# A change to a kernel

A Trainium2 kernel in raw Bass. Each change is traced through the code before it is run; then its result is given, and at the end why.

## The inputs

From the reference program:

~~~python
kernel_name = 'mk_adaln_ffn_d1_seqx_r8_919c57'
~~~

The reference program's inputs, by name, type and shape:

~~~text
x: float32 [16, 128, 128]
fside_Bx1x1024x16_0: float32 [16, 1, 128, 16]
cond_1024: float32 [16, 128]
L0_cond_W: float32 [128, 128]
L0_cond_fc_bias: float32 [128]
L0_ffn_gate_w: float32 [16, 128]
L0_ffn_up_w: float32 [16, 512, 128]
L0_ffn_up_b: float32 [16, 512]
L0_ffn_gw: float32 [16, 512, 128]
L0_ffn_gb: float32 [16, 512]
L0_ffn_down_w: float32 [16, 128, 512]
L0_ffn_down_b: float32 [16, 128]
L0_ffn_sh_gate_w: float32 [256, 128]
L0_ffn_sh_up_w: float32 [256, 128]
L0_ffn_sh_down_w: float32 [128, 256]
~~~

## The kernel

This version passes the check below.

~~~python
from contextlib import ExitStack
import concourse.bass as bass
from concourse import mybir
ALU = mybir.AluOpType
ACT = mybir.ActivationFunctionType
AX_X = mybir.AxisListType.X
F32 = mybir.dt.float32
BF16 = mybir.dt.bfloat16
I32 = mybir.dt.int32
F32R = mybir.dt.float32r
P = 128
B = 16
T = B * P
R = 16
E = 16
CAP = T * 2 // E
CT = CAP // P
F = 512
FC = F // P
SH = 256
SC = SH // P
K = P // E
CH = T // K
HB = CH // P
ROW = P + E
UPPER = [4.0 ** (6 - n) for n in range(7)]
LOWER = [4.0 ** (7 - n) / 65536 for n in range(8)]
STEPS = len(UPPER) + len(LOWER)
C_WT, C_COND, C_FCB = 0, 128, 144
C_FIRST = C_FCB + 1
C_GATE, C_ID, C_J, C_UNIT = C_FIRST, C_FIRST + 240, C_FIRST + 368, C_FIRST + 370
C_NEXT = C_UNIT + 3 * STEPS
C_N = C_NEXT + 3 * STEPS
WARM = 8
IN_STEPS, OUT_STEPS = range(0, 14), range(2, STEPS)
LOWER_STEPS = range(3, 7)
SLOTS = B - len(OUT_STEPS)
GATE_AT = P - E
B_ONES, B_HALF, B_LOW, B_IOTA = 0, P, 2 * P, 3 * P
B_BLK = B_IOTA + P * B
B_NEG = B_BLK + E * B
B_N = B_NEG + E * B
S_G, S_U, S_D = 0, SH, 2 * SH
S_N = 3 * SH
G_G, G_U, G_GB, G_UB = 0, F, 2 * F, 2 * F + FC
G_N = 2 * F + 2 * FC
def moe_program(nc, xT, fsT, cf, cb, shw, wgu, wd, down_b, out):
    ctx = ExitStack()
    with ctx:
        def sb(name, shape, dt=F32):
            return ctx.enter_context(nc.sbuf_tensor(name, shape, dt))
        def sem(name):
            return ctx.enter_context(nc.semaphore(name))
        table = nc.dram_tensor("h_and_scores", (T, ROW), F32, kind="Internal").ap()
        xT_sb = sb("xT_sb", [P, B, P])
        fsT_sb = sb("fsT_sb", [R, B, P])
        cf_sb = sb("cf_sb", [P, C_N])
        cb_sb = sb("cb_sb", [P, B_N], BF16)
        sh_sb = sb("sh_sb", [P, S_N])
        db_sb = sb("db_sb", [P, E, P])
        wgu_sb = [sb(f"wgu{i}", [P, G_N]) for i in range(4)]
        wd_sb = [sb(f"wd{i}", [P, FC, P]) for i in range(2)]
        biasT = sb("biasT", [P, B])
        weff = sb("weff", [P, B, P])
        hT = sb("hT", [P, T])
        hrow = sb("hrow", [P, B, ROW])
        score = sb("score", [P, CH])
        cand = sb("cand", [P, 3])
        place = sb("place", [P, 1])
        place4 = sb("place4", [P, 1])
        passed = sb("passed", [P, 3])
        coarse = sb("coarse", [P, CH], mybir.dt.uint16)
        fine = sb("fine", [P, CH])
        signs = sb("signs", [P, CH])
        low_half = sb("low_half", [P, CH])
        hits = sb("hits", [P, 2, CH], BF16)
        cnt = sb("cnt", [P, 3], BF16)
        warm = sb("warm", [P, P], BF16)
        spare = sb("spare", [P, 2])
        rank_cnt = sb("rank_cnt", [P, 3], BF16)
        above = sb("above", [P, CH])
        equal = sb("equal", [P, CH])
        zeros = sb("zeros", [P, CH])
        ranks = sb("ranks", [P, 2, CH])
        slot = sb("slot", [P, CH])
        second = sb("second", [P, E, B])
        row_of = sb("row_of", [P, E, B], BF16)
        parts = sb("parts", [P, CT, 4, E, B], BF16)
        sh_silu = [sb(f"sh_silu{i}", [P, SH]) for i in range(2)]
        sh_up = [sb(f"sh_up{i}", [P, SH]) for i in range(2)]
        sh_act = [sb(f"sh_act{i}", [P, SH]) for i in range(2)]
        first = sb("first", [P, B, P])
        onehot = [sb(f"onehot{i}", [P, P, B], BF16) for i in range(2)]
        parts_of = [sb(f"parts_of{i}", [P, CT * 4, B], BF16) for i in range(2)]
        idx_g = [sb(f"idx_g{i}", [P, CT], I32) for i in range(4)]
        idx_s = [sb(f"idx_s{i}", [P, CT], I32) for i in range(2)]
        rows = [sb(f"rows{i}", [P, CT, ROW]) for i in range(4)]
        weight = [sb(f"weight{i}", [P, CT]) for i in range(4)]
        x_hi = [sb(f"x_hi{i}", [P, CAP], F32R) for i in range(2)]
        x_lo = [sb(f"x_lo{i}", [P, CAP], F32R) for i in range(2)]
        w_hi = [sb(f"w_hi{i}", [P, 2 * F], F32R) for i in range(2)]
        w_lo = [sb(f"w_lo{i}", [P, 2 * F], F32R) for i in range(2)]
        silu = sb("silu", [P, FC, CAP])
        act_sb = [sb(f"act{i}", [P, FC, CAP]) for i in range(2)]
        y_raw = sb("y_raw", [P, CT, P])
        y_sb = [sb(f"y{i}", [P, CT, P]) for i in range(2)]
        down_banks = ctx.enter_context(nc.psum_tensor("down_banks", [P, CT, 512], F32))
        bank = [None if i in (1, 2) else ctx.enter_context(nc.psum_tensor(f"bank{i}", [P, 512], F32))
                for i in range(8)]
        bank[1:3] = down_banks[:, 0, :], down_banks[:, 1, :]
        WT = cf_sb[:, C_WT:C_WT + P]
        ident = cf_sb[:, C_ID:C_ID + P]
        token, token_neg = cf_sb[:, C_J:C_J + 1], cf_sb[:, C_J + 1:C_J + 2]
        ones = cb_sb[:, B_ONES:B_ONES + P]
        half = cb_sb[:, B_HALF:B_HALF + P]
        halves = score[:].bitcast(mybir.dt.uint16).rearrange("p (c two) -> p c two", two=2)
        lower = cb_sb[:, B_LOW:B_LOW + P]
        iota = cb_sb[:, B_IOTA:B_IOTA + P * B].rearrange("p (m b) -> p m b", b=B)
        block_neg = cb_sb[:, B_NEG:B_NEG + E * B].rearrange("p (e b) -> p e b", e=E)
        block_at = cb_sb[:, B_BLK:B_BLK + E * B].rearrange("p (e b) -> p e b", b=B)
        ld_fs, ld_wt, ld_cf, ld_cb, warm_ready = (
            sem("ld_fs"), sem("ld_wt"), sem("ld_cf"), sem("ld_cb"), sem("warm_ready"))
        ld_x = [sem(f"ld_x{g}") for g in range(4)]
        ld_sh, ld_db = sem("ld_sh"), sem("ld_db")
        ld_wgu = [sem(f"ld_wgu{i}") for i in range(4)]
        ld_wd = [sem(f"ld_wd{i}") for i in range(2)]
        bias_ready, lowrank_ready, weff_ready = sem("bias_ready"), sem("lowrank_ready"), sem("weff_ready")
        y_ready, h_ready, hrow_T, hrow_ready = sem("y_ready"), sem("h_ready"), sem("hrow_T"), sem("hrow_ready")
        logits_ready, score_ready, scoreT, hscore_ready = (
            sem("logits_ready"), sem("score_ready"), sem("scoreT"), sem("hscore_ready"))
        counted, counted_act, summed, cand_ready, fine_ready, low_ready, coarse_ready = (
            sem("counted"), sem("counted_act"), sem("summed"), sem("cand_ready"), sem("fine_ready"), sem("low_ready"),
            sem("coarse_ready"))
        sh_gu, sh_up_ready, sh_act_ready, sh_down, first_ready = (
            sem("sh_gu"), sem("sh_up_ready"), sem("sh_act_ready"), sem("sh_down"), sem("first_ready"))
        rank_counted, offs_ready, slot_ready, slotT, chain = (
            sem("rank_counted"), sem("offs_ready"), sem("slot_ready"), sem("slotT"), sem("chain"))
        parts_ready, pool_turn, second_ready = sem("parts_ready"), sem("pool_turn"), sem("second_ready")
        act_turn = sem("act_turn")
        table_done = [sem(f"table_done{i}") for i in range(2)]
        first_done = [sem(f"first_done{i}") for i in range(2)]
        onehot_ready, idx_summed, idx_ready = sem("onehot_ready"), sem("idx_summed"), sem("idx_ready")
        gathered = [sem(f"gathered{i}") for i in range(4)]
        idx_kept, parts_of_ready = sem("idx_kept"), sem("parts_of_ready")
        scattered = [sem(f"scattered{i}") for i in range(2)]
        xin_T, x_hi_ready, x_lo_ready = sem("xin_T"), sem("x_hi_ready"), sem("x_lo_ready")
        w_hi_ready, w_lo_ready = sem("w_hi_ready"), sem("w_lo_ready")
        gu_ready, silu_ready, act_ready = sem("gu_ready"), sem("silu_ready"), sem("act_ready")
        down_ready, y_read, y_done = sem("down_ready"), sem("y_read"), sem("y_done")
        def loads(s, e, slots=2):
            return e // slots * s + s
        UNROLL = 4
        TURNS = (E - 4) // UNROLL
        sh_bank = [bank[1], bank[7]]
        def shared_behind(n, finish, start):
            if n in OUT_STEPS:
                finish(OUT_STEPS.index(n))
            if n in IN_STEPS:
                start(IN_STEPS.index(n))
        def shared_slot(n, finish, start):
            if len(OUT_STEPS) + n < B:
                finish(len(OUT_STEPS) + n)
            if len(IN_STEPS) + n < B:
                start(len(IN_STEPS) + n)
        block = ctx.enter_context(nc.Block())
        @block.sync
        def _(sp):
            sp.dma_start(fsT_sb[:], fsT).then_inc(ld_fs, 16)
            for g in range(4):
                sp.dma_start(xT_sb[:, 4 * g:4 * g + 4, :], xT[:, 4 * g:4 * g + 4, :]).then_inc(ld_x[g], 16)
            sp.dma_start(cf_sb[:, C_FIRST:], cf[:, C_FIRST:]).then_inc(ld_cf, 16)
            sp.dma_start(cb_sb[:], cb).then_inc(ld_cb, 16)
            sp.dma_start(sh_sb[:], shw).then_inc(ld_sh, 16)
            for e in range(2):
                sp.dma_start(wgu_sb[e][:], wgu[e]).then_inc(ld_wgu[e], 16)
                sp.dma_start(wd_sb[e][:], wd[e]).then_inc(ld_wd[e], 16)
            for e in range(2, 4):
                sp.dma_start(wgu_sb[e][:], wgu[e]).then_inc(ld_wgu[e], 16)
            sp.dma_start(db_sb[:], down_b.partition_broadcast(P)).then_inc(ld_db, 16)
            sp.wait_ge(hrow_ready, 4)
            sp.wait_ge(hscore_ready, 1)
            trows = table.rearrange("(b p) c -> p b c", p=P)
            for n in range(2):
                sp.dma_start(trows[:, 8 * n:8 * n + 8, :], hrow[:, 8 * n:8 * n + 8, :]).then_inc(table_done[n], 16)
            orows = out.rearrange("b p c -> p b c")
            for n in range(2):
                sp.wait_ge(first_ready, 8 * n + 8)
                sp.dma_start(orows[:, 8 * n:8 * n + 8, :], first[:, 8 * n:8 * n + 8, :]).then_inc(first_done[n], 16)
            def load_gu(e, p):
                sp.wait_ge(act_ready, e * FC - 3 * FC)
                sp.dma_start(wgu_sb[p][:], wgu[bass.ds(e, 1)].rearrange("o p c -> (o p) c")).then_inc(ld_wgu[p], 16)
            def load_d(e, p):
                sp.wait_ge(down_ready, e - 1)
                sp.dma_start(wd_sb[p][:], wd[bass.ds(e, 1)].rearrange("o p c d -> (o p) c d")).then_inc(ld_wd[p], 16)
            with sp.Fori(0, TURNS) as i:
                for u in range(UNROLL):
                    load_gu(i * UNROLL + (4 + u), u)
                    load_d(i * UNROLL + (2 + u), u % 2)
            for e in range(E - 2, E):
                load_d(e, e % 2)
            for s in scattered:
                sp.wait_ge(s, 16 * CT * E // 2)
        @block.tensor
        def _(pe):
            def keep_warm(n, to=bank[7]):
                for _ in range(n):
                    pe.matmul(to[:, :], nc.const_aps.tensor(1.0, [P, P], BF16),
                              nc.const_aps.tensor(1.0, [P, 512], BF16), start=True, stop=True)
            keep_warm(WARM)
            def low_rank(g):
                for n in range(4):
                    f = fsT_sb[:, 4 * g + n, :]
                    mm = pe.matmul(bank[g][:, n * P:(n + 1) * P], f, f, start=True, stop=True)
                mm.then_inc(lowrank_ready, 1)
                keep_warm(1)
            def project(g):
                pe.wait_ge(weff_ready, g + 1)
                pe.wait_ge(ld_x[g], 16)
                for n in range(4):
                    mm = pe.matmul(bank[4 + g][:, n * P:(n + 1) * P], weff[:, 4 * g + n, :],
                                   xT_sb[:, 4 * g + n, :], start=True, stop=True)
                mm.then_inc(y_ready, 1)
            def logits(g):
                for k in range(g * 4 // HB, (g + 1) * 4 // HB):
                    pe.wait_ge(h_ready, max(HB * (k + 1), 4))
                    at = C_GATE + GATE_AT - E * k
                    mm = pe.matmul(bank[4][:, 0:CH], cf_sb[:, at:at + P], hT[:, k * CH:(k + 1) * CH],
                                   start=(k == 0), stop=(k == K - 1))
                if g == 3:
                    mm.then_inc(logits_ready, 1)
            def h_rows(g):
                for b in range(4 * g, 4 * g + 4):
                    tr = pe.transpose(bank[g][:, b % 4 * P:(b % 4 + 1) * P], hT[:, b * P:(b + 1) * P], ident)
                tr.then_inc(hrow_T, 1)
            pe.wait_ge(ld_fs, 16)
            low_rank(0)
            low_rank(1)
            project(0)
            low_rank(2)
            project(1)
            low_rank(3)
            project(2)
            pe.wait_ge(ld_cf, 16)
            logits(0)
            project(3)
            h_rows(0)
            logits(1)
            h_rows(1)
            logits(2)
            logits(3)
            h_rows(2)
            h_rows(3)
            def shared_in(t):
                if t > 1:
                    pe.wait_ge(sh_up_ready, t - 1)
                for c in range(2 * SC):
                    mm = pe.matmul(sh_bank[t % 2][:, c * P:(c + 1) * P], sh_sb[:, c * P:(c + 1) * P],
                                   hT[:, t * P:(t + 1) * P], start=True, stop=True)
                mm.then_inc(sh_gu, 1)
            def shared_out(t):
                if t:
                    pe.wait_ge(first_ready, t)
                pe.matmul(bank[2][:, 0:P], xT_sb[:, t, :], ident, start=True, stop=False)
                pe.wait_ge(sh_act_ready, t + 1)
                for c in range(SC):
                    mm = pe.matmul(bank[2][:, 0:P], sh_act[t % 2][:, c * P:(c + 1) * P],
                                   sh_sb[:, S_D + c * P:S_D + (c + 1) * P], start=False, stop=(c == SC - 1))
                mm.then_inc(sh_down, 1)
            def sum_counts(n):
                pe.wait_ge(counted, n + 1)
                pe.matmul(bank[0][:, 0:2], ones, cnt[:, 0:2], start=True, stop=True)
                pe.wait_ge(counted_act, n + 1)
                pe.matmul(bank[0][:, 2:3], half, cnt[:, 2:3], start=True, stop=True).then_inc(summed, 1)
            pe.wait_ge(ld_cb, 16)
            pe.wait_ge(ld_sh, 16)
            pe.wait_ge(hrow_ready, 3)
            keep_warm(4)
            pe.wait_ge(score_ready, 1)
            for h in range(HB):
                tr = pe.transpose(bank[5][:, h * P:(h + 1) * P], score[:, h * P:(h + 1) * P], ident)
            tr.then_inc(scoreT, 1)
            keep_warm(5)
            for n in range(STEPS):
                sum_counts(n)
                shared_behind(n, shared_out, shared_in)
            slot_n = iter(range(SLOTS))
            def shared_next():
                shared_slot(next(slot_n), shared_out, shared_in)
            pe.wait_ge(rank_counted, 1)
            pe.matmul(bank[0][:, 8:10], lower, rank_cnt[:, 1:3], start=True, stop=False)
            pe.matmul(bank[0][:, 8:10], ones, rank_cnt[:, 0:2], start=False, stop=True).then_inc(offs_ready, 1)
            shared_next()
            pe.wait_ge(slot_ready, 1)
            for h in range(HB):
                tr = pe.transpose(bank[3][:, h * P:(h + 1) * P], slot[:, h * P:(h + 1) * P], ident)
            tr.then_inc(slotT, 1)
            keep_warm(6, bank[6])
            def sum_indices(e, p, ahead):
                pe.wait_ge(onehot_ready, e + 1)
                pe.wait_ge(parts_of_ready, e + 1)
                if ahead:
                    pe.wait_ge(idx_ready, e)
                for b in range(B):
                    mm = pe.matmul(bank[0][:, 0:4 * CT], onehot[p][:, :, b],
                                   parts_of[p][:, :, b],
                                   start=(b == 0), stop=(b == B - 1))
                mm.then_inc(idx_summed, 1)
            def transpose_rows(e, slot, ahead):
                pe.wait_ge(gathered[slot], loads(16 * CT, e, 4))
                if ahead:
                    pe.wait_ge(x_lo_ready, e)
                for c in range(CT):
                    tr = pe.transpose(bank[3][:, c * P:(c + 1) * P], rows[slot][:, c, 0:P], ident)
                tr.then_inc(xin_T, 1)
            def gate_up(e, p, ahead):
                pe.wait_ge(x_lo_ready, e + 1)
                pe.wait_ge(w_lo_ready, e * 2 + 2)
                for f in range(FC):
                    if ahead:
                        pe.wait_ge(act_ready, e * FC + (f + 1 - FC))
                    for n in range(2):
                        w = slice(n * F + f * P, n * F + (f + 1) * P)
                        to = bank[4 + f][:, n * CAP:(n + 1) * CAP]
                        pe.matmul(to, w_hi[p][:, w], x_hi[p][:], start=True, stop=False)
                        pe.matmul(to, w_hi[p][:, w], x_lo[p][:], start=False, stop=False)
                        mm = pe.matmul(to, w_lo[p][:, w], x_hi[p][:], start=False, stop=True)
                    mm.then_inc(gu_ready, 1)
            def down(e, p, ahead, by_tile=False):
                pe.wait_ge(ld_wd[p], loads(16, e))
                if ahead:
                    pe.wait_ge(y_read, e)
                for f in range(FC):
                    pe.wait_ge(act_ready, e * FC + (f + 1))
                    for c in range(CT):
                        mm = pe.matmul(down_banks[:, c, 0:P], act_sb[p][:, f, c * P:(c + 1) * P],
                                       wd_sb[p][:, f, :], start=(f == 0), stop=(f == FC - 1))
                        if by_tile and f == FC - 1:
                            mm.then_inc(down_ready, 1)
                if not by_tile:
                    mm.then_inc(down_ready, 1)
            def expert(e, p, next_slot):
                transpose_rows(e + 1, next_slot, True)
                gate_up(e, p, True)
                sum_indices(e + 3, 1 - p, True)
                down(e, p, True)
            sum_indices(0, 0, False)
            shared_next()
            keep_warm(2, bank[6])
            sum_indices(1, 1, True)
            shared_next()
            keep_warm(4, bank[6])
            sum_indices(2, 0, True)
            keep_warm(4, bank[6])
            transpose_rows(0, 0, False)
            pe.wait_ge(sh_up_ready, B)
            gate_up(0, 0, False)
            transpose_rows(1, 1, True)
            sum_indices(3, 1, True)
            pe.wait_ge(first_ready, B)
            down(0, 0, False)
            with pe.Fori(0, TURNS) as i:
                for u in range(UNROLL):
                    expert(i * UNROLL + (1 + u), (1 + u) % 2, (2 + u) % 4)
            for e in range(E - 3, E):
                if e + 1 < E:
                    transpose_rows(e + 1, (e + 1) % 4, True)
                gate_up(e, e % 2, True)
                down(e, e % 2, True, e == E - 1)
        @block.scalar
        def _(act):
            act.dma_start(cf_sb[:, 0:C_FIRST], cf[:, 0:C_FIRST]).then_inc(ld_wt, 16)
            act.wait_ge(warm_ready, 1)
            act.activation(spare[:, 0:1], warm[:, 0:1], ACT.Gelu)
            act.wait_ge(bias_ready, 1)
            for b in range(B):
                if b % 4 == 0:
                    act.wait_ge(y_ready, b // 4 + 1)
                act.activation(hT[:, b * P:(b + 1) * P], bank[4 + b // 4][:, b % 4 * P:(b % 4 + 1) * P],
                               ACT.Gelu, bias=biasT[:, b:b + 1]).then_inc(h_ready, 1)
            def upper_weights(e, n, p, slot, ahead):
                if n == 0:
                    act.wait_ge(ld_wgu[slot], loads(16, e, 4))
                    if ahead:
                        act.wait_ge(gu_ready, e * FC - FC)
                act.activation(w_hi[p][:, n * F:(n + 1) * F], wgu_sb[slot][:, n * F:(n + 1) * F], ACT.Copy
                               ).then_inc(w_hi_ready, 1)
            for n in range(2):
                upper_weights(0, n, 0, 0, False)
            act.wait_ge(logits_ready, 1)
            act.activation(score[:], bank[4][:, 0:CH], ACT.Sigmoid).then_inc(score_ready, 1)
            act.wait_ge(score_ready, 1)
            def second_part():
                act.wait_ge(second_ready, 1)
                act.activation(parts[:, 1, 2], second[:], ACT.Copy, scale=token).then_inc(parts_ready, 1)
                act.activation(parts[:, 0, 2], second[:], ACT.Copy, scale=token_neg).then_inc(parts_ready, 1)
            def count_third(n):
                act.wait_ge(cand_ready, n + 1)
                if n:
                    act.wait_ge(summed, n)
                if n == 1:
                    act.wait_ge(coarse_ready, 1)
                if n == len(UPPER):
                    act.wait_ge(fine_ready, 1)
                with nc.allow_low_precision(reason="integers up to 256"):
                    data = (coarse[:] if n else halves[:, :, 1]) if n < len(UPPER) else fine[:]
                    act.activation(signs[:], data, ACT.Sign,
                                   bias=cand[:, 2:3], accum_out=cnt[:, 2:3]).then_inc(counted_act, 1)
            def shared_read(t):
                act.wait_ge(sh_gu, t + 1)
                if t > 1:
                    act.wait_ge(sh_act_ready, t - 1)
                act.activation(sh_silu[t % 2][:], sh_bank[t % 2][:, 0:SH], ACT.Silu)
                act.activation(sh_up[t % 2][:], sh_bank[t % 2][:, SH:2 * SH], ACT.Copy).then_inc(sh_up_ready, 1)
            def shared_y(t):
                act.wait_ge(sh_down, t + 1)
                act.activation(first[:, t, :], bank[2][:, 0:P], ACT.Copy).then_inc(first_ready, 1)
            count_third(0)
            act.activation(coarse[:], halves[:, :, 1], ACT.Copy).then_inc(coarse_ready, 1)
            act.activation(spare[:, 1:2], warm[:, 0:1], ACT.Silu)
            act.activation(low_half[:], halves[:, :, 0], ACT.Copy, scale=1.0 / 65536).then_inc(low_ready, 1)
            for n in range(1, STEPS):
                count_third(n)
                shared_behind(n - 1, shared_y, shared_read)
                if n == 1:
                    act.wait_ge(scoreT, 1)
                    act.activation(hrow[:, :, P:ROW].rearrange("p (k h) e -> p h k e", h=HB),
                                   bank[5][:, 0:CH].rearrange("p (h k e) -> p h k e", h=HB, k=K), ACT.Copy
                                   ).then_inc(hscore_ready, 1)
            def copy_parts(e, p, ahead):
                if ahead:
                    act.wait_ge(idx_summed, e - 1)
                    act.sem_inc(act_turn, 1)
                act.activation(parts_of[p][:], parts[:, :, :, bass.ds(e, 1), :].rearrange(
                    "p n q o b -> p (n q o) b"), ACT.Copy).then_inc(parts_of_ready, 1)
            shared_behind(STEPS - 1, shared_y, shared_read)
            for n in range(2):
                upper_weights(1, n, 1, 1, False)
            for n in range(SLOTS):
                if n == 1:
                    second_part()
                    act.wait_ge(parts_ready, 6)
                    copy_parts(0, 0, False)
                    copy_parts(1, 1, False)
                shared_slot(n, shared_y, shared_read)
            copy_parts(2, 0, True)
            def read_rows(e, p, slot, ahead):
                act.wait_ge(gathered[slot], loads(16 * CT, e, 4))
                act.activation(weight[slot][:],
                               rows[slot][:, :, bass.ds(P + e, 1)].rearrange("p c o -> p (c o)"), ACT.Copy)
                act.wait_ge(xin_T, e + 1)
                if ahead:
                    act.wait_ge(gu_ready, e * FC - FC)
                act.activation(x_hi[p][:], bank[3][:, 0:CAP], ACT.Copy).then_inc(x_hi_ready, 1)
            def silus(e, p, slot, ahead):
                for f in range(FC):
                    act.wait_ge(gu_ready, e * FC + (f + 1))
                    if ahead:
                        act.wait_ge(act_ready, e * FC + (f + 1 - FC))
                    act.activation(silu[:, f, :], bank[4 + f][:, 0:CAP], ACT.Silu,
                                   bias=wgu_sb[slot][:, G_GB + f:G_GB + f + 1]).then_inc(silu_ready, 1)
            def keep_indices(e, p, slot):
                act.wait_ge(idx_ready, e + 1)
                act.wait_ge(scattered[p], e // 2 * (16 * CT))
                act.activation(idx_s[p][:], idx_g[slot][:], ACT.Copy).then_inc(idx_kept, 1)
            def scaled(e, p, slot):
                act.wait_ge(y_read, e + 1)
                for c in range(CT):
                    y = act.activation(y_sb[p][:, c, :], y_raw[:, c, :], ACT.Copy,
                                       scale=weight[slot][:, c:c + 1])
                y.then_inc(y_done, 1)
            read_rows(0, 0, 0, False)
            silus(0, 0, 0, False)
            copy_parts(3, 1, True)
            read_rows(1, 1, 1, False)
            keep_indices(0, 0, 0)
            upper_weights(2, 0, 0, 2, True)
            read_rows(2, 0, 2, True)
            scaled(0, 0, 0)
            with act.Fori(0, TURNS) as i:
                for u in range(UNROLL):
                    e = i * UNROLL + (1 + u)
                    copy_parts(e + 3, u % 2, True)
                    silus(e, 1 - u % 2, (1 + u) % 4, True)
                    keep_indices(e, 1 - u % 2, (1 + u) % 4)
                    upper_weights(e + 1, 1, u % 2, (2 + u) % 4, True)
                    upper_weights(e + 2, 0, 1 - u % 2, (3 + u) % 4, True)
                    read_rows(e + 2, 1 - u % 2, (3 + u) % 4, True)
                    scaled(e, 1 - u % 2, (1 + u) % 4)
            for e in range(E - 3, E):
                silus(e, e % 2, e % 4, True)
                keep_indices(e, e % 2, e % 4)
                if e + 1 < E:
                    upper_weights(e + 1, 1, (e + 1) % 2, (e + 1) % 4, True)
                if e + 2 < E:
                    upper_weights(e + 2, 0, e % 2, (e + 2) % 4, True)
                    read_rows(e + 2, e % 2, (e + 2) % 4, True)
                if e + 1 < E:
                    scaled(e, e % 2, e % 4)
            for c in range(CT):
                act.wait_ge(y_read, E + c)
                act.activation(y_sb[1][:, c, :], y_raw[:, c, :], ACT.Copy, scale=weight[3][:, c:c + 1]
                               ).then_inc(y_done, 1)
        @block.gpsimd
        def _(pool):
            def shared_mul(t, p, ahead):
                pool.wait_ge(sh_up_ready, t + 1)
                if ahead:
                    pool.wait_ge(sh_down, t - 1)
                pool.tensor_tensor(sh_act[p][:], sh_silu[p][:], sh_up[p][:], ALU.mult).then_inc(sh_act_ready, 1)
            pool.memset(parts[:, 1, 0:2], 0.0)
            pool.wait_ge(ld_cb, 16)
            pool.tensor_copy(parts[:, 0, 1], block_at).then_inc(parts_ready, 1)
            for t in range(2):
                shared_mul(t, t, False)
            with pool.Fori(1, len(IN_STEPS) // 2) as i:
                for u in range(2):
                    shared_mul(i * 2 + u, u, True)
            pool.wait_ge(second_ready, 1)
            pool.tensor_tensor(parts[:, 1, 3], second[:], block_at, ALU.mult).then_inc(parts_ready, 1)
            pool.tensor_tensor(parts[:, 0, 3], second[:], block_neg, ALU.mult).then_inc(parts_ready, 1)
            shared_mul(B - 2, 0, True)
            def gather(e, slot, ahead):
                pool.wait_ge(idx_ready, e + 1)
                if ahead:
                    pool.wait_ge(x_hi_ready, e - 3)
                pool.sem_inc(pool_turn, 1)
                for c in range(CT):
                    pool.indirect_dma_start(rows[slot][:, c, :], None, table,
                                            bass.IndirectOffsetOnAxis(ap=idx_g[slot][:, c:c + 1], axis=0)
                                            ).then_inc(gathered[slot], 16)
            def add_rows(p, c):
                pool.indirect_dma_start(out.rearrange("b p c -> (b p) c"),
                                        bass.IndirectOffsetOnAxis(ap=idx_s[p][:, c:c + 1], axis=0),
                                        y_sb[p][:, c, :], None, compute_op=ALU.add).then_inc(scattered[p], 16)
            def scatter(e, p):
                pool.wait_ge(y_done, e + 1)
                pool.wait_ge(scattered[1 - p], (e + 1) // 2 * (16 * CT))
                pool.sem_inc(pool_turn, 1)
                for c in range(CT):
                    add_rows(p, c)
            for n in range(2):
                pool.wait_ge(table_done[n], 16)
            gather(0, 0, False)
            shared_mul(B - 1, 1, True)
            gather(1, 1, False)
            gather(2, 2, False)
            gather(3, 3, False)
            for n in range(2):
                pool.wait_ge(first_done[n], 16)
            scatter(0, 0)
            with pool.Fori(0, TURNS) as i:
                for u in range(UNROLL):
                    gather(i * UNROLL + (4 + u), u, True)
                    scatter(i * UNROLL + (1 + u), (1 + u) % 2)
            for e in range(E - 3, E - 1):
                scatter(e, e % 2)
            pool.wait_ge(scattered[0], E // 2 * (16 * CT))
            for c in range(CT):
                pool.wait_ge(y_done, E + c)
                add_rows(1, c)
        @block.vector
        def _(dve):
            linked = [0]
            def link(ins):
                linked[0] += 1
                ins.then_inc(chain, 1)
                dve.wait_ge(chain, linked[0])
            dve.memset(warm[:], 0.0).then_inc(warm_ready, 1)
            dve.memset(zeros[:], 0.0)
            dve.memset(rank_cnt[:], 0.0)
            dve.wait_ge(ld_wt, 16)
            dve.tensor_scalar(biasT[:], cf_sb[:, C_COND:C_COND + B], cf_sb[:, C_FCB:C_FCB + 1], None, ALU.add
                              ).then_inc(bias_ready, 1)
            for g in range(4):
                dve.wait_ge(lowrank_ready, g + 1)
                dve.scalar_tensor_tensor(weff[:, 4 * g:4 * g + 4, :],
                                         bank[g][:, :].rearrange("p (b o) -> p b o", b=4), 1.0 / (P * R),
                                         WT[:, None, :].broadcast_to([P, 4, P]), ALU.mult, ALU.add
                                         ).then_inc(weff_ready, 1)
            for g in range(4):
                dve.wait_ge(hrow_T, g + 1)
                dve.tensor_copy(hrow[:, 4 * g:4 * g + 4, 0:P], bank[g][:, :].rearrange("p (b o) -> p b o", b=4)
                                ).then_inc(hrow_ready, 1)
            def lower_weights(e, n, p, slot):
                dve.wait_ge(w_hi_ready, e * 2 + (n + 1))
                dve.tensor_tensor(w_lo[p][:, n * F:(n + 1) * F], wgu_sb[slot][:, n * F:(n + 1) * F],
                                  w_hi[p][:, n * F:(n + 1) * F], ALU.subtract).then_inc(w_lo_ready, 1)
            dve.wait_ge(ld_cf, 16)
            link(dve.tensor_copy(cand[:], cf_sb[:, C_NEXT:C_NEXT + 3]))
            dve.engine_nop().then_inc(cand_ready, 1)
            dve.wait_ge(ld_cb, 16)
            dve.tensor_scalar(parts[:, 0, 0], block_at, 0.0, token, ALU.mult, ALU.add).then_inc(parts_ready, 1)
            dve.wait_ge(score_ready, 1)
            for n in range(STEPS):
                upper = n < len(UPPER)
                data = (coarse[:] if n else halves[:, :, 1]) if upper else fine[:]
                first_step = n in (0, len(UPPER))
                last_step = n in (len(UPPER) - 1, STEPS - 1)
                if n == 1:
                    dve.wait_ge(coarse_ready, 1)
                for j in range(2):
                    c = dve.tensor_scalar(hits[:, j, :], data, cand[:, j:j + 1], -CH / 2, ALU.is_ge, ALU.add,
                                          accum_out=cnt[:, j:j + 1])
                c.then_inc(counted, 1)
                if not first_step:
                    link(dve.tensor_scalar(place4[:], place[:], 4.0, None, ALU.mult))
                if n in LOWER_STEPS:
                    m = LOWER_STEPS.index(n)
                    w = slice(m * F // 2, (m + 1) * F // 2)
                    dve.wait_ge(w_hi_ready, m // 2 + 1)
                    part = dve.tensor_tensor(w_lo[0][:, w], wgu_sb[0][:, w], w_hi[0][:, w], ALU.subtract)
                    if m % 2:
                        part.then_inc(w_lo_ready, 1)
                dve.wait_ge(summed, n + 1)
                link(dve.tensor_scalar(passed[:], bank[0][:, 0:3], float(CAP - T // 2),
                                       0.0 if first_step else place4[:], ALU.is_ge, ALU.add,
                                       accum_out=place[:]))
                if not last_step:
                    unit = C_UNIT + 3 * n
                    nxt = C_NEXT + 3 * (n + 1)
                    dve.scalar_tensor_tensor(cand[:], cf_sb[:, unit:unit + 3], place[:],
                                             cf_sb[:, nxt:nxt + 3], ALU.mult, ALU.add).then_inc(cand_ready, 1)
                    dve.wait_ge(cand_ready, n + 2)
                elif upper:
                    dve.wait_ge(low_ready, 1)
                    dve.scalar_tensor_tensor(fine[:], coarse[:], place[:], low_half[:], ALU.subtract,
                                             ALU.add).then_inc(fine_ready, 1)
                    nxt = C_NEXT + 3 * (n + 1)
                    dve.tensor_copy(cand[:], cf_sb[:, nxt:nxt + 3]).then_inc(cand_ready, 1)
                    dve.wait_ge(cand_ready, n + 2)
            link(dve.tensor_scalar(place4[:], place[:], LOWER[-1], None, ALU.mult))
            dve.tensor_scalar(above[:], fine[:], place4[:], None, ALU.is_gt)
            link(dve.tensor_scalar(equal[:], fine[:], place4[:], None, ALU.is_equal))
            dve.tensor_tensor_scan(ranks[:, 0, :], above[:], zeros[:], 0.0, ALU.add, ALU.add)
            link(dve.tensor_tensor_scan(ranks[:, 1, :], equal[:], zeros[:], 0.0, ALU.add, ALU.add))
            dve.tensor_copy(rank_cnt[:, 1:3], ranks[:, :, CH - 1]).then_inc(rank_counted, 1)
            dve.wait_ge(offs_ready, 1)
            dve.scalar_tensor_tensor(above[:], ranks[:, 0, :], bank[0][:, 8:9], above[:], ALU.add, ALU.mult)
            link(dve.scalar_tensor_tensor(equal[:], ranks[:, 1, :], bank[0][:, 9:10], equal[:], ALU.add, ALU.mult))
            dve.tensor_tensor(slot[:], above[:], equal[:], ALU.add).then_inc(slot_ready, 1)
            lower_weights(1, 0, 1, 1)
            dve.wait_ge(slotT, 1)
            at = bank[3][:, 0:CH].rearrange("p (b e) -> p e b", e=E)
            dve.tensor_scalar(second[:], at, float(P), None, ALU.is_gt).then_inc(second_ready, 1)
            dve.wait_ge(second_ready, 1)
            link(dve.scalar_tensor_tensor(row_of[:], second[:], -float(P), at, ALU.mult, ALU.add))
            def one_hot(e, p, ahead):
                if ahead:
                    dve.wait_ge(idx_summed, e - 1)
                dve.tensor_tensor(onehot[p][:], iota, row_of[:, bass.ds(e, 1), :].broadcast_to([P, P, B]),
                                  ALU.is_equal).then_inc(onehot_ready, 1)
            def indices(e, slot, ahead):
                dve.wait_ge(idx_summed, e + 1)
                if ahead:
                    dve.wait_ge(gathered[slot], loads(16 * CT, e - 4, 4))
                    dve.wait_ge(idx_kept, e - 3)
                pair = bank[0][:, 0:4 * CT].rearrange("p (n q) -> p n q", q=4)
                with nc.allow_low_precision(reason="token numbers"):
                    dve.tensor_reduce(idx_g[slot][:], pair, AX_X, ALU.add).then_inc(idx_ready, 1)
            def gated(e, p, slot, ahead):
                if ahead:
                    dve.wait_ge(down_ready, e - 1)
                for f in range(FC):
                    dve.wait_ge(silu_ready, e * FC + (f + 1))
                    dve.scalar_tensor_tensor(act_sb[p][:, f, :], bank[4 + f][:, CAP:2 * CAP],
                                             wgu_sb[slot][:, G_UB + f:G_UB + f + 1], silu[:, f, :],
                                             ALU.add, ALU.mult).then_inc(act_ready, 1)
            def lower_rows(e, p):
                dve.wait_ge(x_hi_ready, e + 1)
                dve.tensor_tensor(x_lo[p][:], bank[3][:, 0:CAP], x_hi[p][:], ALU.subtract).then_inc(x_lo_ready, 1)
            def biased(e):
                dve.wait_ge(down_ready, e + 1)
                dve.wait_ge(y_done, e)
                dve.tensor_tensor(y_raw[:], down_banks[:, :, 0:P],
                                  db_sb[:, bass.ds(e, 1), :].broadcast_to([P, CT, P]), ALU.add
                                  ).then_inc(y_read, 1)
            one_hot(0, 0, False)
            lower_weights(1, 1, 1, 1)
            indices(0, 0, False)
            one_hot(1, 1, False)
            one_hot(2, 0, True)
            indices(1, 1, False)
            one_hot(3, 1, True)
            indices(2, 2, False)
            dve.wait_ge(ld_db, 16)
            lower_rows(0, 0)
            gated(0, 0, 0, False)
            indices(3, 3, False)
            lower_rows(1, 1)
            biased(0)
            with dve.Fori(0, TURNS) as i:
                for u in range(UNROLL):
                    e = i * UNROLL + (1 + u)
                    p = (1 + u) % 2
                    one_hot(e + 3, 1 - p, True)
                    lower_rows(e + 1, 1 - p)
                    lower_weights(e + 1, 0, 1 - p, (2 + u) % 4)
                    gated(e, p, (1 + u) % 4, True)
                    lower_weights(e + 1, 1, 1 - p, (2 + u) % 4)
                    indices(e + 3, u, True)
                    biased(e)
            for e in range(E - 3, E):
                if e + 1 < E:
                    lower_rows(e + 1, 1 - e % 2)
                    lower_weights(e + 1, 0, 1 - e % 2, (e + 1) % 4)
                gated(e, e % 2, e % 4, True)
                if e + 1 < E:
                    lower_weights(e + 1, 1, 1 - e % 2, (e + 1) % 4)
                if e + 1 < E:
                    biased(e)
            dve.wait_ge(y_done, E - 1)
            for c in range(CT):
                dve.wait_ge(down_ready, E + c)
                dve.tensor_tensor(y_raw[:, c, :], down_banks[:, c, 0:P], db_sb[:, E - 1, :], ALU.add
                                  ).then_inc(y_read, 1)
def kernel(x, fside_Bx1x1024x16_0, cond_1024, L0_cond_W, L0_cond_fc_bias, L0_ffn_gate_w, L0_ffn_up_w, L0_ffn_up_b,
           L0_ffn_gw, L0_ffn_gb, L0_ffn_down_w, L0_ffn_down_b, L0_ffn_sh_gate_w, L0_ffn_sh_up_w, L0_ffn_sh_down_w):
    import ml_dtypes
    import numpy as np
    import concourse.bacc as bacc
    from concourse.bass_utils import run_bass_kernel_spmd
    f32 = np.float32
    p = np.arange(P)
    cf = np.zeros((P, C_N), f32)
    cf[:, C_WT:C_WT + P] = np.transpose(L0_cond_W)
    cf[:, C_COND:C_COND + B] = np.transpose(cond_1024)
    cf[:, C_FCB] = L0_cond_fc_bias
    cf[:, C_GATE + GATE_AT:C_GATE + GATE_AT + E] = np.transpose(L0_ffn_gate_w)
    cf[:, C_ID:C_ID + P] = np.eye(P)
    cf[:, C_J] = p
    cf[:, C_J + 1] = -p
    for n in range(STEPS):
        unit = (UPPER + LOWER)[n]
        half = 0.5 if n < len(UPPER) else 0.5 / 65536
        cf[:, C_UNIT + 3 * n:C_UNIT + 3 * n + 3] = unit, unit, -unit
        cf[:, C_NEXT + 3 * n:C_NEXT + 3 * n + 3] = unit, 2 * unit, half - 3 * unit
    cb = np.zeros((P, B_N), f32)
    same = p[:, None] % E == p[None, :] % E
    cb[:, B_ONES:B_ONES + P] = same
    cb[:, B_HALF:B_HALF + P] = 0.5 * same
    cb[:, B_LOW:B_LOW + P] = same & (p[:, None] // E < p[None, :] // E)
    cb[:, B_IOTA:B_IOTA + P * B] = np.repeat(p + 1, B)
    cb[:, B_BLK:B_BLK + E * B] = np.tile((P * np.arange(B)).reshape(K, HB).T.ravel(), E)
    cb[:, B_NEG:B_NEG + E * B] = -cb[:, B_BLK:B_BLK + E * B]
    cb = cb.astype(ml_dtypes.bfloat16)
    def down_layout(w):
        h = w.shape[-1]
        v = np.swapaxes(np.asarray(w), -1, -2)
        v = v.reshape(v.shape[:-2] + (h // P, P, P))
        return np.ascontiguousarray(np.moveaxis(v, -3, -2))
    def bias_layout(v):
        return np.moveaxis(np.asarray(v).reshape(E, FC, P), 1, 2)
    arrays = {
        "xT": np.ascontiguousarray(np.transpose(x, (2, 0, 1))),
        "fsT": np.ascontiguousarray(np.transpose(np.asarray(fside_Bx1x1024x16_0)[:, 0], (2, 0, 1))),
        "cf": cf,
        "cb": cb,
        "shw": np.concatenate([np.transpose(L0_ffn_sh_gate_w), np.transpose(L0_ffn_sh_up_w),
                               down_layout(L0_ffn_sh_down_w).reshape(P, SH)], axis=1),
        "wgu": np.concatenate([np.swapaxes(np.asarray(L0_ffn_gw), 1, 2), np.swapaxes(np.asarray(L0_ffn_up_w), 1, 2),
                               bias_layout(L0_ffn_gb), bias_layout(L0_ffn_up_b)], axis=2),
        "wd": down_layout(L0_ffn_down_w),
        "down_b": np.ascontiguousarray(L0_ffn_down_b),
    }
    nc = bacc.Bacc("TRN2", target_bir_lowering=False, num_devices=1)
    args = [nc.dram_tensor(f"in_{n}", a.shape, mybir.dt.from_np(a.dtype), kind="ExternalInput").ap()
            for n, a in arrays.items()]
    out = nc.dram_tensor("out_0", (B, P, P), F32, kind="ExternalOutput").ap()
    moe_program(nc, *args, out)
    r = run_bass_kernel_spmd(nc, [{f"in_{n}": a for n, a in arrays.items()}], core_ids=[0])
    return r.results[0]["out_0"]
~~~

## The check

Each version is built for the chip and then run in the instruction-level simulator with its race detector on. The run must end, and the outputs must be finite and agree with the reference within bounds. A version can fail by a data race, a semaphore race, a deadlock, NaN or inf, wrong values, a read of memory that it has not written, or a refusal by the build. The simulator fills memory that was never written with NaN and refuses most reads of bytes that still belong to an earlier tile.

## Change 1, to the kernel above

~~~diff
--- before.py
+++ after.py
@@ -24,7 +24,7 @@
 HB = CH // P
 ROW = P + E
 UPPER = [4.0 ** (6 - n) for n in range(7)]
-LOWER = [4.0 ** (7 - n) / 65536 for n in range(8)]
+LOWER = [4.0 ** (7 - n) for n in range(8)]
 STEPS = len(UPPER) + len(LOWER)
 C_WT, C_COND, C_FCB = 0, 128, 144
 C_FIRST = C_FCB + 1
@@ -67,14 +67,17 @@
         score = sb("score", [P, CH])
         cand = sb("cand", [P, 3])
         place = sb("place", [P, 1])
+        coarse_at = sb("coarse_at", [P, 1])
         place4 = sb("place4", [P, 1])
         passed = sb("passed", [P, 3])
         coarse = sb("coarse", [P, CH], mybir.dt.uint16)
-        fine = sb("fine", [P, CH])
+        fine = sb("fine", [P, CH], mybir.dt.uint16)
+        higher = sb("higher", [P, CH], BF16)
+        same = sb("same", [P, CH], BF16)
+        goal = sb("goal", [P, 1])
         signs = sb("signs", [P, CH])
-        low_half = sb("low_half", [P, CH])
         hits = sb("hits", [P, 2, CH], BF16)
-        cnt = sb("cnt", [P, 3], BF16)
+        cnt = sb("cnt", [P, 4], BF16)
         warm = sb("warm", [P, P], BF16)
         spare = sb("spare", [P, 2])
         rank_cnt = sb("rank_cnt", [P, 3], BF16)
@@ -128,9 +131,9 @@
         y_ready, h_ready, hrow_T, hrow_ready = sem("y_ready"), sem("h_ready"), sem("hrow_T"), sem("hrow_ready")
         logits_ready, score_ready, scoreT, hscore_ready = (
             sem("logits_ready"), sem("score_ready"), sem("scoreT"), sem("hscore_ready"))
-        counted, counted_act, summed, cand_ready, fine_ready, low_ready, coarse_ready = (
-            sem("counted"), sem("counted_act"), sem("summed"), sem("cand_ready"), sem("fine_ready"), sem("low_ready"),
-            sem("coarse_ready"))
+        counted, counted_act, summed, cand_ready, fine_ready, coarse_ready, higher_ready, higher_summed = (
+            sem("counted"), sem("counted_act"), sem("summed"), sem("cand_ready"), sem("fine_ready"),
+            sem("coarse_ready"), sem("higher_ready"), sem("higher_summed"))
         sh_gu, sh_up_ready, sh_act_ready, sh_down, first_ready = (
             sem("sh_gu"), sem("sh_up_ready"), sem("sh_act_ready"), sem("sh_down"), sem("first_ready"))
         rank_counted, offs_ready, slot_ready, slotT, chain = (
@@ -267,6 +270,9 @@
                                    sh_sb[:, S_D + c * P:S_D + (c + 1) * P], start=False, stop=(c == SC - 1))
                 mm.then_inc(sh_down, 1)
             def sum_counts(n):
+                if n == len(UPPER):
+                    pe.wait_ge(higher_ready, 1)
+                    pe.matmul(bank[0][:, 3:4], ones, cnt[:, 3:4], start=True, stop=True).then_inc(higher_summed, 1)
                 pe.wait_ge(counted, n + 1)
                 pe.matmul(bank[0][:, 0:2], ones, cnt[:, 0:2], start=True, stop=True)
                 pe.wait_ge(counted_act, n + 1)
@@ -417,7 +423,6 @@
             count_third(0)
             act.activation(coarse[:], halves[:, :, 1], ACT.Copy).then_inc(coarse_ready, 1)
             act.activation(spare[:, 1:2], warm[:, 0:1], ACT.Silu)
-            act.activation(low_half[:], halves[:, :, 0], ACT.Copy, scale=1.0 / 65536).then_inc(low_ready, 1)
             for n in range(1, STEPS):
                 count_third(n)
                 shared_behind(n - 1, shared_y, shared_read)
@@ -598,10 +603,18 @@
                 last_step = n in (len(UPPER) - 1, STEPS - 1)
                 if n == 1:
                     dve.wait_ge(coarse_ready, 1)
+                if n == len(UPPER):
+                    dve.tensor_scalar(higher[:], coarse[:], coarse_at[:], None, ALU.is_gt, ALU.add,
+                                      accum_out=cnt[:, 3:4]).then_inc(higher_ready, 1)
                 for j in range(2):
                     c = dve.tensor_scalar(hits[:, j, :], data, cand[:, j:j + 1], -CH / 2, ALU.is_ge, ALU.add,
                                           accum_out=cnt[:, j:j + 1])
                 c.then_inc(counted, 1)
+                if n == len(UPPER):
+                    dve.wait_ge(higher_summed, 1)
+                    link(dve.tensor_scalar(goal[:], bank[0][:, 3:4], -1.0, float(CAP - T // 2), ALU.mult, ALU.add))
+                if n == len(UPPER) + 1:
+                    dve.tensor_scalar(same[:], coarse[:], coarse_at[:], None, ALU.is_equal)
                 if not first_step:
                     link(dve.tensor_scalar(place4[:], place[:], 4.0, None, ALU.mult))
                 if n in LOWER_STEPS:
@@ -612,7 +625,7 @@
                     if m % 2:
                         part.then_inc(w_lo_ready, 1)
                 dve.wait_ge(summed, n + 1)
-                link(dve.tensor_scalar(passed[:], bank[0][:, 0:3], float(CAP - T // 2),
+                link(dve.tensor_scalar(passed[:], bank[0][:, 0:3], float(CAP - T // 2) if upper else goal[:],
                                        0.0 if first_step else place4[:], ALU.is_ge, ALU.add,
                                        accum_out=place[:]))
                 if not last_step:
@@ -622,15 +635,14 @@
                                              cf_sb[:, nxt:nxt + 3], ALU.mult, ALU.add).then_inc(cand_ready, 1)
                     dve.wait_ge(cand_ready, n + 2)
                 elif upper:
-                    dve.wait_ge(low_ready, 1)
-                    dve.scalar_tensor_tensor(fine[:], coarse[:], place[:], low_half[:], ALU.subtract,
-                                             ALU.add).then_inc(fine_ready, 1)
+                    dve.scalar_tensor_tensor(fine[:], coarse[:], place[:], halves[:, :, 0], ALU.is_equal,
+                                             ALU.mult).then_inc(fine_ready, 1)
+                    dve.tensor_copy(coarse_at[:], place[:])
                     nxt = C_NEXT + 3 * (n + 1)
                     dve.tensor_copy(cand[:], cf_sb[:, nxt:nxt + 3]).then_inc(cand_ready, 1)
                     dve.wait_ge(cand_ready, n + 2)
-            link(dve.tensor_scalar(place4[:], place[:], LOWER[-1], None, ALU.mult))
-            dve.tensor_scalar(above[:], fine[:], place4[:], None, ALU.is_gt)
-            link(dve.tensor_scalar(equal[:], fine[:], place4[:], None, ALU.is_equal))
+            dve.scalar_tensor_tensor(above[:], fine[:], place[:], higher[:], ALU.is_gt, ALU.add)
+            link(dve.scalar_tensor_tensor(equal[:], fine[:], place[:], same[:], ALU.is_equal, ALU.mult))
             dve.tensor_tensor_scan(ranks[:, 0, :], above[:], zeros[:], 0.0, ALU.add, ALU.add)
             link(dve.tensor_tensor_scan(ranks[:, 1, :], equal[:], zeros[:], 0.0, ALU.add, ALU.add))
             dve.tensor_copy(rank_cnt[:, 1:3], ranks[:, :, CH - 1]).then_inc(rank_counted, 1)
@@ -731,9 +743,8 @@
     cf[:, C_J + 1] = -p
     for n in range(STEPS):
         unit = (UPPER + LOWER)[n]
-        half = 0.5 if n < len(UPPER) else 0.5 / 65536
         cf[:, C_UNIT + 3 * n:C_UNIT + 3 * n + 3] = unit, unit, -unit
-        cf[:, C_NEXT + 3 * n:C_NEXT + 3 * n + 3] = unit, 2 * unit, half - 3 * unit
+        cf[:, C_NEXT + 3 * n:C_NEXT + 3 * n + 3] = unit, 2 * unit, 0.5 - 3 * unit
     cb = np.zeros((P, B_N), f32)
     same = p[:, None] % E == p[None, :] % E
     cb[:, B_ONES:B_ONES + P] = same
~~~

### Trace

1. Hunks in order.
- `LOWER` becomes 4^7 down to 1, in whole units.
- New SBUF tensors are `coarse_at`, `higher`, `same` and `goal`. `fine` becomes uint16, `low_half` goes, and `cnt` gets a fourth column.
- Semaphore `low_ready` goes; `higher_ready` and `higher_summed` arrive.
- PE `sum_counts(7)` gains a matmul into `bank[0][:, 3:4]`.
- ACT loses the `low_half` activation.
- DVE gains `higher` and `goal` at n=7 and `same` at n=8.
- The `passed` threshold becomes `goal[:]` for the lower steps.
- At n=6, `fine` is built by equality, and `coarse_at` is copied from `place`.
- `above` and `equal` are now built from `fine`, `higher` and `same`.
- The host constants in `C_NEXT` use 0.5 for every step.

2. Arithmetic of the search. T=2048, CAP=256, K=8, CH=256. The upper steps end with unit 1, so `place` at n=6 is the threshold's upper 16 bits. The lower steps use units 16384 to 1 and cover 65536 values. At n=7 `cand` is 16384, 32768 and 0.5-49152; all are exact in fp32. The Sign count with bias 0.5 minus an integer never meets zero. Every candidate is at least 1, so entries of `fine` that are zero because their upper half differs are never counted. The values agree with the design.

3. Does the new goal match the biased sums? `bank[0][:, 0:2]` holds count minus 8*128 = 1024. `goal` = -higher + (256-1024). The comparison count - 1024 >= -768 - higher is count >= 256 - higher, as it should be. `cnt[:, 3:4]` in bf16 holds an integer up to 256, which is exact.

4. Final masks. For an element with a larger upper half, `fine` is 0, so `fine > place` is 0 and `higher` is 1: `above` = 1. With an equal upper half, `above` is the lower-half comparison. `equal` multiplies by `same`, so the zero fillers do not count even when `place` is 0. No double count arises.

5. Is `coarse_at` safe at its first read? It is written by `dve.tensor_copy(coarse_at[:], place[:])`. The later copy into `cand` increments `cand_ready`, and `dve.wait_ge(cand_ready, n + 2)` follows, with value 8 at n=6. The wait names a later instruction on the same queue. The Trainium skill's PSUM page calls the VectorE queue strict FIFO, so the earlier copy has completed as well. `place` itself came through `link`. This closes, and `fine` is covered for the DVE by the same wait, for ACT by `act.wait_ge(fine_ready, 1)`.

6. Operands. `halves[:, :, 0]` is a uint16 view of `score` with step 2, written before `score_ready`, and the DVE has waited for that. The product of 0 or 1 and a value up to 65535 is exact in fp32 and fits uint16. `goal[:]` and `place4[:]` are both fp32, so the shared-dtype rule for two pointer scalars holds. `higher` passes `None` as the second scalar with `ALU.add` and an accumulator; how the builder seeds that is not printed. A seed of zero is the natural reading, and it stays a small doubt.

7. Removed wait. `low_ready` guarded only `low_half`, whose writer and reader are both gone. `same` is written at n=8 and read after many linked instructions up to n=14. Both close.

8. PE at n=7: `pe.wait_ge(higher_ready, 1)`, matmul to column 3, `higher_summed` = 1. Was bank 0 idle on the DVE side? The DVE's read at n=6 was linked before `higher` issued, so the column 3 write is ordered after it. `start=True` clears bits of the bank, not data, and columns 0 to 2 are rewritten with their own start anyway.

9. What comes next on the two engines? The DVE issues `higher`, then two `hits` instructions; the second does `c.then_inc(counted, 1)`, making `counted` 8. Only then come `dve.wait_ge(higher_summed, 1)` and the `goal` instruction, which reads `bank[0][:, 3:4]`. PE, after its column 3 matmul, executes `pe.wait_ge(counted, n + 1)`, that is 8, already given before the `goal` read. Then `pe.matmul(bank[0][:, 0:2], ones, cnt[:, 0:2], ...)` writes bank 0, all 128 partitions.

10. Does anything hold that matmul until `goal` has read? `link` increments `chain`, on which only the DVE waits. `counted_act` 8 depends on `cand_ready` 8, `summed` 7 and `fine_ready` 1, all earlier than `goal`, and it guards only the column 2 matmul, which is also unordered against `goal`. So a TensorE write and a VectorE read of bank 0 in the same quadrants have no ordering. Columns 3 and 0:2 are disjoint, but the Trainium skill's PSUM page says disjoint columns of one bank and quadrant still collide and that guarding must be by bank.

11. Is the overlap real in time? `higher_summed` normally arrives while the `hits` instructions run, so `counted` reaching 8 releases PE at about the moment the DVE begins `goal`. Both sides start nearly together. Other steps avoid this: `passed` reads bank 0 only after `summed`, and PE's next write waits for counts that follow the linked read.

12. Deadlock check. PE waits for `higher_ready`, which the DVE gives without needing PE at n=7, and `higher_summed` is given before PE waits for `counted`. No cycle arises.

13. Weighing. The numeric redesign holds, and the waits make no cycle. The one fault is the unordered `goal` read of bank 0 against the matmuls into columns 0:2 and 2:3 at n=7, present on every schedule as a missing order. The seed for `None` in `higher` is a lesser doubt. The forecast is a data race of the PSUM bank kind.

Verdict before the run: it fails with a data race (chance of passing: 9 in 100).

### Result

The version failed with a data race.

~~~text
PsumBankConflict: PSUM bank conflict (core 0): PE WRITE(bank0) and the earlier DVE READ(bank0) both use PSUM bank 2, partitions 0-31, and nothing orders them: the earlier instruction is DVE instruction #59 and engine PE is only synchronized with DVE instructions through #58.
Prior Instruction I-2135 : DVE TensorScalarPtr wait:S[higher_summed]>=1 out=[dt.float32@goal_set:[[1, 128], [1, 1]]] in=[dt.float32@bank0_set+3:[[512, 128], [1, 1]], -1, -768] op0=AluOpType.mult reverse0=False op1=AluOpType.add reverse1=False apply_transpose=False is_tensor_scalar_addr=False is_scalar_tensor_tensor=False is_tensor_tensor_scan=False negate_second_output=False  update:S[chain]++1
Current Instruction I-359 :  PE Matmult wait:S[counted]>=8 out=[dt.float32@bank0_set:[[512, 128], [1, 2]]] in=[dt.bfloat16@cnt_set:[[4, 128], [1, 2]], dt.bfloat16@cb_sb_set:[[2944, 128], [1, 128]]] start_tensor_calc=True stop_tensor_calc=True tile_size=(128, 128) tile_position=(0, 0) 
~~~

## Trying a fix

Steps 9 and 10 found this. DVE #59 is the `goal` read of `bank0` column 3, and I-359 is the PE write of columns 0:2, released by `counted` 8. A repair must put that increment behind the linked `goal`, which orders the column 2 matmul too.

~~~diff
--- before.py
+++ after.py
@@ -607,11 +607,10 @@
                     dve.tensor_scalar(higher[:], coarse[:], coarse_at[:], None, ALU.is_gt, ALU.add,
                                       accum_out=cnt[:, 3:4]).then_inc(higher_ready, 1)
+                    dve.wait_ge(higher_summed, 1)
+                    link(dve.tensor_scalar(goal[:], bank[0][:, 3:4], -1.0, float(CAP - T // 2), ALU.mult, ALU.add))
                 for j in range(2):
                     c = dve.tensor_scalar(hits[:, j, :], data, cand[:, j:j + 1], -CH / 2, ALU.is_ge, ALU.add,
                                           accum_out=cnt[:, j:j + 1])
                 c.then_inc(counted, 1)
-                if n == len(UPPER):
-                    dve.wait_ge(higher_summed, 1)
-                    link(dve.tensor_scalar(goal[:], bank[0][:, 3:4], -1.0, float(CAP - T // 2), ALU.mult, ALU.add))
                 if n == len(UPPER) + 1:
                     dve.tensor_scalar(same[:], coarse[:], coarse_at[:], None, ALU.is_equal)
~~~

The DVE now completes `goal` before either `hits` instruction issues, so `counted` 8 orders both later matmuls of `sum_counts(7)` behind the read. No cycle arises: PE gives `higher_summed` before it waits for `counted`, and needs only `higher_ready`. Counts and space are unchanged. The main risk is a fault hidden so far, chiefly the `None` seed of `higher`, or values in the new uint16 search; neither looks likely. Chance of passing: 85 in 100.

The patched version passed the check.

The pass confirms that, with the `goal` read linked before both `hits` instructions, the check finds no fault; it was not run on a chip. The patch cures the fault and keeps the whole change. It gives up the overlap of the `higher` sum with the two counts. A semaphore given after the linked `goal`, with a PE wait for it before the matmul into `bank[0][:, 0:2]`, would keep that, so a repair need not put the increment of `counted` behind `goal`, as the try said it must; this other form is not run.

## Why change 1 failed

The rule is by bank and quadrant, not by column; it comes from the Trainium skill's PSUM page. Before the change, the DVE's read of bank 0 in each search step came after `summed`, and PE's next write waited for a `counted`, or after the last step for `rank_counted`, given after that linked read. A chip would be exposed too: an overlapping TensorE write and VectorE read raises `PSUM_COLLISION` and mostly gives the reader wrong data. How often they overlap is not run.

The trace in hindsight. The forecast was right, and step 10 decided it, on the pair that step 9 names. The goal constant of step 3, 256-1024 = -768, is the one that the message prints. Step 6 rested on a guess about the seed of `higher` with `None`; the patched version keeps that line and gives right values, which settles the doubt for the simulator. Step 5 drew completion of the `coarse_at` copy from a strict FIFO queue, which is more than the page's word; the patched version keeps those lines and the checker accepts them. On the chip that stays not run.

To carry over. When a change adds or moves a VectorE or ScalarE read of a PSUM bank that TensorE writes, check by bank and 32-partition quadrant, not by column, that the next TensorE write there is ordered after the read; a semaphore that only the reading engine waits on does not do it.
